# Vector engine step of the CIN kernel: placement of the layer-1 feature sum and the waits around the rotation products

A Trainium2 kernel in raw Bass, reviewed for correctness before it was run.

## The reference

~~~python
import numpy as np
import jax
import jax.numpy as jnp
def _softmax(x, axis=-1):
    return jax.nn.softmax(x, axis=axis)
def _gelu(x):
    return jax.nn.gelu(x, approximate=True)
def _silu(x):
    return jax.nn.silu(x)
def _sigmoid(x):
    return jax.nn.sigmoid(x)
def _layernorm(x, axis=-1, eps=1e-05):
    m = jnp.mean(x, axis=axis, keepdims=True)
    v = jnp.var(x, axis=axis, keepdims=True)
    return (x - m) / jnp.sqrt(v + eps)
def _scatter_add(tgt, idx, src, axis=0):
    return tgt.at[idx].add(src)
def _segment_sum(src, seg, n):
    return jax.ops.segment_sum(src, seg, n)
kernel_name = 'mk_dlrm_tower_d1_rec_r8_5099cc'
def setup_inputs(seed: int=0):
    np.random.seed(seed)
    _w = jnp.asarray
    def _rec_inputs():
        import jax
        import jax.numpy as jnp
        _tk = jax.random.key(seed)
        dense_ctx = jax.random.normal(jax.random.fold_in(_tk, 190), (1024, 16), jnp.float32)
        ids = jnp.stack([jax.random.randint(jax.random.fold_in(_tk, 200 + f), (1024,), 0, v, jnp.int32) for f, v in enumerate([125000, 125000, 125000, 1250, 1000, 1000, 12500, 12500, 1000, 12500, 1000, 1250, 12500, 1250, 1000, 1250, 1000, 12500, 12500, 12500, 12500, 1250, 1000, 1000, 1250, 1000, 1250, 1000, 1250, 1250, 1000, 1000])], axis=1)
        tbl_0 = 0.05 * jax.random.normal(jax.random.fold_in(_tk, 500 + 0), (125000, 64), jnp.float32)
        tbl_1 = 0.05 * jax.random.normal(jax.random.fold_in(_tk, 500 + 1), (125000, 64), jnp.float32)
        tbl_2 = 0.05 * jax.random.normal(jax.random.fold_in(_tk, 500 + 2), (125000, 64), jnp.float32)
        tbl_3 = 0.05 * jax.random.normal(jax.random.fold_in(_tk, 500 + 3), (1250, 64), jnp.float32)
        tbl_4 = 0.05 * jax.random.normal(jax.random.fold_in(_tk, 500 + 4), (1000, 64), jnp.float32)
        tbl_5 = 0.05 * jax.random.normal(jax.random.fold_in(_tk, 500 + 5), (1000, 64), jnp.float32)
        tbl_6 = 0.05 * jax.random.normal(jax.random.fold_in(_tk, 500 + 6), (12500, 64), jnp.float32)
        tbl_7 = 0.05 * jax.random.normal(jax.random.fold_in(_tk, 500 + 7), (12500, 64), jnp.float32)
        tbl_8 = 0.05 * jax.random.normal(jax.random.fold_in(_tk, 500 + 8), (1000, 64), jnp.float32)
        tbl_9 = 0.05 * jax.random.normal(jax.random.fold_in(_tk, 500 + 9), (12500, 64), jnp.float32)
        tbl_10 = 0.05 * jax.random.normal(jax.random.fold_in(_tk, 500 + 10), (1000, 64), jnp.float32)
        tbl_11 = 0.05 * jax.random.normal(jax.random.fold_in(_tk, 500 + 11), (1250, 64), jnp.float32)
        tbl_12 = 0.05 * jax.random.normal(jax.random.fold_in(_tk, 500 + 12), (12500, 64), jnp.float32)
        tbl_13 = 0.05 * jax.random.normal(jax.random.fold_in(_tk, 500 + 13), (1250, 64), jnp.float32)
        tbl_14 = 0.05 * jax.random.normal(jax.random.fold_in(_tk, 500 + 14), (1000, 64), jnp.float32)
        tbl_15 = 0.05 * jax.random.normal(jax.random.fold_in(_tk, 500 + 15), (1250, 64), jnp.float32)
        tbl_16 = 0.05 * jax.random.normal(jax.random.fold_in(_tk, 500 + 16), (1000, 64), jnp.float32)
        tbl_17 = 0.05 * jax.random.normal(jax.random.fold_in(_tk, 500 + 17), (12500, 64), jnp.float32)
        tbl_18 = 0.05 * jax.random.normal(jax.random.fold_in(_tk, 500 + 18), (12500, 64), jnp.float32)
        tbl_19 = 0.05 * jax.random.normal(jax.random.fold_in(_tk, 500 + 19), (12500, 64), jnp.float32)
        tbl_20 = 0.05 * jax.random.normal(jax.random.fold_in(_tk, 500 + 20), (12500, 64), jnp.float32)
        tbl_21 = 0.05 * jax.random.normal(jax.random.fold_in(_tk, 500 + 21), (1250, 64), jnp.float32)
        tbl_22 = 0.05 * jax.random.normal(jax.random.fold_in(_tk, 500 + 22), (1000, 64), jnp.float32)
        tbl_23 = 0.05 * jax.random.normal(jax.random.fold_in(_tk, 500 + 23), (1000, 64), jnp.float32)
        tbl_24 = 0.05 * jax.random.normal(jax.random.fold_in(_tk, 500 + 24), (1250, 64), jnp.float32)
        tbl_25 = 0.05 * jax.random.normal(jax.random.fold_in(_tk, 500 + 25), (1000, 64), jnp.float32)
        tbl_26 = 0.05 * jax.random.normal(jax.random.fold_in(_tk, 500 + 26), (1250, 64), jnp.float32)
        tbl_27 = 0.05 * jax.random.normal(jax.random.fold_in(_tk, 500 + 27), (1000, 64), jnp.float32)
        tbl_28 = 0.05 * jax.random.normal(jax.random.fold_in(_tk, 500 + 28), (1250, 64), jnp.float32)
        tbl_29 = 0.05 * jax.random.normal(jax.random.fold_in(_tk, 500 + 29), (1250, 64), jnp.float32)
        tbl_30 = 0.05 * jax.random.normal(jax.random.fold_in(_tk, 500 + 30), (1000, 64), jnp.float32)
        tbl_31 = 0.05 * jax.random.normal(jax.random.fold_in(_tk, 500 + 31), (1000, 64), jnp.float32)
        _rk = jax.random.fold_in(_tk, 7)
        W_top1 = 0.0693375 * jax.random.normal(jax.random.fold_in(_tk, 801), (208, 512), jnp.float32)
        W_top2 = 0.0441942 * jax.random.normal(jax.random.fold_in(_tk, 802), (512, 256), jnp.float32)
        W_top3 = 0.0625 * jax.random.normal(jax.random.fold_in(_tk, 803), (256, 1), jnp.float32)
        b_top1 = jnp.zeros((512,), jnp.float32)
        b_top2 = jnp.zeros((256,), jnp.float32)
        return (dense_ctx, ids, tbl_0, tbl_1, tbl_2, tbl_3, tbl_4, tbl_5, tbl_6, tbl_7, tbl_8, tbl_9, tbl_10, tbl_11, tbl_12, tbl_13, tbl_14, tbl_15, tbl_16, tbl_17, tbl_18, tbl_19, tbl_20, tbl_21, tbl_22, tbl_23, tbl_24, tbl_25, tbl_26, tbl_27, tbl_28, tbl_29, tbl_30, tbl_31, W_top1, b_top1, W_top2, b_top2, W_top3)
    dense_ctx, ids, tbl_0, tbl_1, tbl_2, tbl_3, tbl_4, tbl_5, tbl_6, tbl_7, tbl_8, tbl_9, tbl_10, tbl_11, tbl_12, tbl_13, tbl_14, tbl_15, tbl_16, tbl_17, tbl_18, tbl_19, tbl_20, tbl_21, tbl_22, tbl_23, tbl_24, tbl_25, tbl_26, tbl_27, tbl_28, tbl_29, tbl_30, tbl_31, W_top1, b_top1, W_top2, b_top2, W_top3 = _rec_inputs()
    def _L0_rec_setup():
        import jax, jax.numpy as jnp
        import numpy as np
        B, F_SIZE, DIM = (256, 32, 64)
        LAYER_SIZES = (128, 128)
        def _cin_forward(inputs, Ws, bs):
            batch, _, dim = inputs.shape
            x0 = inputs
            h = inputs
            finals = []
            n_layers = len(Ws)
            for i in range(n_layers):
                H = h.shape[1]
                M = x0.shape[1]
                z = jnp.einsum('bhd,bmd->bhmd', h, x0).reshape(batch, H * M, dim)
                out = jnp.einsum('bcd,oc->bod', z, Ws[i]) + bs[i][None, :, None]
                out = jax.nn.relu(out)
                size = Ws[i].shape[0]
                if i != n_layers - 1:
                    h = out[:, :size // 2, :]
                    finals.append(out[:, size // 2:, :])
                else:
                    finals.append(out)
            result = jnp.concatenate(finals, axis=1)
            return jnp.sum(result, axis=-1)
        key = jax.random.key(seed)
        k1, k2, k3 = jax.random.split(key, 3)
        inputs = jax.random.normal(k1, (B, F_SIZE, DIM), dtype=jnp.float32)
        W0 = jax.random.normal(k2, (128, F_SIZE * F_SIZE), dtype=jnp.float32) * 0.03
        b0 = jnp.zeros((128,), dtype=jnp.float32)
        W1 = jax.random.normal(k3, (128, 64 * F_SIZE), dtype=jnp.float32) * 0.03
        b1 = jnp.zeros((128,), dtype=jnp.float32)
        return {'inputs': inputs, 'W0': W0, 'b0': b0, 'W1': W1, 'b1': b1}
    _L0_rec_all = _L0_rec_setup()
    _L0_rec_in = {k: v for k, v in _L0_rec_all.items() if k in ('W0', 'b0', 'W1', 'b1')}
    del _L0_rec_all
    return {'dense_ctx': dense_ctx, 'ids': ids, 'tbl_0': tbl_0, 'tbl_1': tbl_1, 'tbl_2': tbl_2, 'tbl_3': tbl_3, 'tbl_4': tbl_4, 'tbl_5': tbl_5, 'tbl_6': tbl_6, 'tbl_7': tbl_7, 'tbl_8': tbl_8, 'tbl_9': tbl_9, 'tbl_10': tbl_10, 'tbl_11': tbl_11, 'tbl_12': tbl_12, 'tbl_13': tbl_13, 'tbl_14': tbl_14, 'tbl_15': tbl_15, 'tbl_16': tbl_16, 'tbl_17': tbl_17, 'tbl_18': tbl_18, 'tbl_19': tbl_19, 'tbl_20': tbl_20, 'tbl_21': tbl_21, 'tbl_22': tbl_22, 'tbl_23': tbl_23, 'tbl_24': tbl_24, 'tbl_25': tbl_25, 'tbl_26': tbl_26, 'tbl_27': tbl_27, 'tbl_28': tbl_28, 'tbl_29': tbl_29, 'tbl_30': tbl_30, 'tbl_31': tbl_31, 'W_top1': W_top1, 'b_top1': b_top1, 'W_top2': W_top2, 'b_top2': b_top2, 'W_top3': W_top3, 'L0_rec_W0': _L0_rec_in['W0'], 'L0_rec_b0': _L0_rec_in['b0'], 'L0_rec_W1': _L0_rec_in['W1'], 'L0_rec_b1': _L0_rec_in['b1']}
def reference(dense_ctx, ids, tbl_0, tbl_1, tbl_2, tbl_3, tbl_4, tbl_5, tbl_6, tbl_7, tbl_8, tbl_9, tbl_10, tbl_11, tbl_12, tbl_13, tbl_14, tbl_15, tbl_16, tbl_17, tbl_18, tbl_19, tbl_20, tbl_21, tbl_22, tbl_23, tbl_24, tbl_25, tbl_26, tbl_27, tbl_28, tbl_29, tbl_30, tbl_31, W_top1, b_top1, W_top2, b_top2, W_top3, L0_rec_W0, L0_rec_b0, L0_rec_W1, L0_rec_b1):
    import jax
    import jax.numpy as jnp
    def _L0_rec_ref(inputs, W0, b0, W1, b1):
        import jax, jax.numpy as jnp
        import numpy as np
        B, F_SIZE, DIM = (256, 32, 64)
        LAYER_SIZES = (128, 128)
        def _cin_forward(inputs, Ws, bs):
            batch, _, dim = inputs.shape
            x0 = inputs
            h = inputs
            finals = []
            n_layers = len(Ws)
            for i in range(n_layers):
                H = h.shape[1]
                M = x0.shape[1]
                z = jnp.einsum('bhd,bmd->bhmd', h, x0).reshape(batch, H * M, dim)
                out = jnp.einsum('bcd,oc->bod', z, Ws[i]) + bs[i][None, :, None]
                out = jax.nn.relu(out)
                size = Ws[i].shape[0]
                if i != n_layers - 1:
                    h = out[:, :size // 2, :]
                    finals.append(out[:, size // 2:, :])
                else:
                    finals.append(out)
            result = jnp.concatenate(finals, axis=1)
            return jnp.sum(result, axis=-1)
        return _cin_forward(inputs, (W0, W1), (b0, b1))
    e = jnp.stack([tbl_0[ids[:, 0]], tbl_1[ids[:, 1]], tbl_2[ids[:, 2]], tbl_3[ids[:, 3]], tbl_4[ids[:, 4]], tbl_5[ids[:, 5]], tbl_6[ids[:, 6]], tbl_7[ids[:, 7]], tbl_8[ids[:, 8]], tbl_9[ids[:, 9]], tbl_10[ids[:, 10]], tbl_11[ids[:, 11]], tbl_12[ids[:, 12]], tbl_13[ids[:, 13]], tbl_14[ids[:, 14]], tbl_15[ids[:, 15]], tbl_16[ids[:, 16]], tbl_17[ids[:, 17]], tbl_18[ids[:, 18]], tbl_19[ids[:, 19]], tbl_20[ids[:, 20]], tbl_21[ids[:, 21]], tbl_22[ids[:, 22]], tbl_23[ids[:, 23]], tbl_24[ids[:, 24]], tbl_25[ids[:, 25]], tbl_26[ids[:, 26]], tbl_27[ids[:, 27]], tbl_28[ids[:, 28]], tbl_29[ids[:, 29]], tbl_30[ids[:, 30]], tbl_31[ids[:, 31]]], axis=1)
    z = _L0_rec_ref(e, L0_rec_W0, L0_rec_b0, L0_rec_W1, L0_rec_b1)
    z = z.reshape(z.shape[0], -1)
    h = jnp.concatenate([z, dense_ctx], axis=1)
    h = jnp.maximum(h @ W_top1 + b_top1, 0.0)
    h = jnp.maximum(h @ W_top2 + b_top2, 0.0)
    y = h @ W_top3
    return y
_drawn_inputs = setup_inputs
def setup_inputs(seed=0):
    import zlib
    import numpy as np
    out = dict(_drawn_inputs(seed))
    spreads = {'b_top1': (0.0, 2.0),
     'b_top2': (0.0, 2.0),
     'L0_rec_b0': (0.0, 0.1),
     'L0_rec_b1': (0.0, 0.568)}
    factors = {'tbl_0': 8.0,
     'tbl_1': 8.0,
     'tbl_2': 8.0,
     'tbl_3': 8.0,
     'tbl_4': 8.0,
     'tbl_5': 8.0,
     'tbl_6': 8.0,
     'tbl_7': 8.0,
     'tbl_8': 8.0,
     'tbl_9': 8.0,
     'tbl_10': 8.0,
     'tbl_11': 8.0,
     'tbl_12': 8.0,
     'tbl_13': 8.0,
     'tbl_14': 8.0,
     'tbl_15': 8.0,
     'tbl_16': 8.0,
     'tbl_17': 8.0,
     'tbl_18': 8.0,
     'tbl_19': 8.0,
     'tbl_20': 8.0,
     'tbl_21': 8.0,
     'tbl_22': 8.0,
     'tbl_23': 8.0,
     'tbl_24': 8.0,
     'tbl_25': 8.0,
     'tbl_26': 8.0,
     'tbl_27': 8.0,
     'tbl_28': 8.0,
     'tbl_29': 8.0,
     'tbl_30': 8.0,
     'tbl_31': 8.0,
     'L0_rec_W0': 8.0,
     'L0_rec_W1': 7.693,
     'dense_ctx': 8.0}
    for name, (base, spread) in spreads.items():
        noise = np.random.default_rng([zlib.crc32(name.encode()), seed]).standard_normal(out[name].shape)
        drawn = base * np.exp(spread * noise) if base else spread * noise
        out[name] = jnp.asarray(drawn.astype(out[name].dtype))
    for name, factor in factors.items():
        out[name] = (out[name] * factor).astype(out[name].dtype)
    return out
~~~

## The kernel before

This version passed the check below.

~~~python
import numpy as np
import concourse.bass as bass
from concourse import mybir
from contextlib import ExitStack
F32 = mybir.dt.float32
F32R = mybir.dt.float32r
I32 = mybir.dt.int32
ALU = mybir.AluOpType
ACT = mybir.ActivationFunctionType
AX = mybir.AxisListType
P = 128
BATCH, FIELDS, DIM, DENSE = 1024, 32, 64, 16
OUT = 128
HID = OUT // 2
QUADS = P // FIELDS
QUAD_ORDER = (0, 2, 1, 3)
ROWS = 16
COLS = ROWS * DIM
BLOCKS = BATCH // ROWS
HALVES = 2
SC = COLS // HALVES
SROWS = ROWS // HALVES
STEPS = BLOCKS * HALVES
LAST = STEPS - 1
BODY = 4
ITERS = STEPS // BODY
LEFT = FIELDS // 2
HBLKS = HID // FIELDS
ROTS = FIELDS // QUADS
LOW = ROTS // 2
GATHERS = FIELDS * ROWS // P
GROUP = P // ROWS
AHEAD = 3
WRITTEN = 16 * 2 * GATHERS
PITCH = BATCH * DIM + 1024
H1, H2 = 512, 256
C1, C2 = H1 // P, H2 // P
MN = BATCH // SC
P1, P2, P3, P4 = (0, 0), (0, LOW), (1, LOW), (1, 0)
def tiles(p, a, b):
    first = p[0] * ROTS + p[1]
    return slice(first + a, first + b)
SPLITS = (tiles(P1, 0, 4), tiles(P2, 0, 4), tiles(P3, 0, 2), tiles(P4, 0, 2))
SIZES = (4, 4, 2, 2)
FIRST = (0, 4, 8, 10)
NSPLIT = sum(SIZES)
WHOLE3, WHOLE4 = tiles(P3, 2, 4), tiles(P4, 2, 4)
def cin_mlp(nc, ids, first_row, tables, dense_t, w0_first, w0_second, w0l_first, w0l_second, w1, b0, b1,
            w_top1, b_top1, w_top2, b_top2, w_top3, y):
    ctx = ExitStack()
    with ctx:
        def sb(name, shape, dt=F32):
            return ctx.enter_context(nc.sbuf_tensor(name, shape, dt))
        def pb(name, shape):
            return ctx.enter_context(nc.psum_tensor(name, shape, F32))
        def sem(name):
            return ctx.enter_context(nc.semaphore(name))
        fields_dram = nc.dram_tensor("fields_dram", (2 * FIELDS, PITCH), F32).ap()
        ids_sb = sb("ids_sb", [P, BLOCKS * GATHERS], I32)
        first_row_sb = sb("first_row_sb", [P, GATHERS], I32)
        idx = [sb(f"idx{b}", [P, GATHERS], I32) for b in range(2)]
        emb = [sb(f"emb{b}", [P, GATHERS, DIM]) for b in range(2)]
        rot_low = [sb(f"rot_low{b}", [P, LOW, SC]) for b in range(4)]
        rot_high = [sb(f"rot_high{b}", [P, LOW, SC]) for b in range(2)]
        xrep = sb("xrep", [P, COLS])
        prod = [sb(f"prod{k}", [P, LOW, SC]) for k in range(4)]
        prod4 = sb("prod4", [P, 2, SC])
        zh = [sb(f"zh{u}", [P, SIZES[u], SC], F32R) for u in range(4)]
        zl = [sb(f"zl{u}", [P, SIZES[u], SC], F32R) for u in range(4)]
        left_x = sb("left_x", [P, SC])
        left_y = sb("left_y", [P, SC])
        left_parts = sb("left_parts", [P, SC], F32R)
        relu0 = sb("relu0", [P, SC])
        relu1 = sb("relu1", [P, SC])
        w0_sb = sb("w0_sb", [P, LOW, OUT])
        w0b_sb = sb("w0b_sb", [P, LOW, OUT])
        w0l_sb = sb("w0l_sb", [P, HALVES, OUT])
        w0lb_sb = sb("w0lb_sb", [P, HALVES, OUT])
        w0l_parts = sb("w0l_parts", [P, HALVES, OUT], F32R)
        w1_sb = sb("w1_sb", [P, HBLKS * ROTS, OUT])
        w1h = sb("w1h", [P, NSPLIT, OUT], F32R)
        w1l = sb("w1l", [P, NSPLIT, OUT], F32R)
        b0_sb = sb("b0_sb", [P, 1])
        b1_sb = sb("b1_sb", [P, 1])
        wt1_sb = sb("wt1_sb", [P, 2, H1])
        bt1_sb = sb("bt1_sb", [P, C1])
        wt2_sb = sb("wt2_sb", [P, C1, H2])
        bt2_sb = sb("bt2_sb", [P, C2])
        wt3_sb = sb("wt3_sb", [P, C2])
        sums0 = sb("sums0", [P, BATCH // 2])
        feat0 = sb("feat0", [P, BATCH])
        feat1 = sb("feat1", [P, BATCH])
        h1_sb = prod
        h2_sb = rot_low[:C2]
        y_sb = xrep
        out0 = pb("out0", [P, SC])
        out1 = pb("out1", [P, SC])
        hrep = [pb(f"hrep{j}", [P, SC]) for j in range(HBLKS)]
        xr = pb("xr", [P, SC])
        lz = pb("lz", [P, SC])
        z4 = pb("z4", [P, 2, SC])
        banks = [t[:, :] for t in (out0, out1, hrep[0], hrep[1], xr, lz)] + [z4[:, 0, :], z4[:, 1, :]]
        ids_loaded = sem("ids_loaded")
        idx_made = sem("idx_made")
        gather_started = sem("gather_started")
        gathered = [sem(f"gathered{b}") for b in range(2)]
        scratch_written = [sem(f"scratch_written{b}") for b in range(2)]
        xrep_loaded = sem("xrep_loaded")
        left_x_loaded = sem("left_x_loaded")
        left_y_loaded = sem("left_y_loaded")
        rot_low_loaded = [sem(f"rot_low_loaded{b}") for b in range(4)]
        rot_high_loaded = [sem(f"rot_high_loaded{b}") for b in range(2)]
        w0_loaded = sem("w0_loaded")
        w1_loaded = sem("w1_loaded")
        bias_loaded = sem("bias_loaded")
        top_loaded = sem("top_loaded")
        w0_folded = sem("w0_folded")
        w0l_rounded = sem("w0l_rounded")
        w0l_split = sem("w0l_split")
        w1_rounded = sem("w1_rounded")
        w1_split = sem("w1_split")
        zeroed = sem("zeroed")
        xr_copied = sem("xr_copied")
        x_made = sem("x_made")
        p1_made = sem("p1_made")
        p2_made = sem("p2_made")
        p3_made = sem("p3_made")
        z4_made = sem("z4_made")
        p4_made = sem("p4_made")
        zh_made = [sem(f"zh_made{u}") for u in range(4)]
        zl_made = [sem(f"zl_made{u}") for u in range(4)]
        split_used = [sem(f"split_used{u}") for u in range(4)]
        whole3_used = sem("whole3_used")
        whole4_used = sem("whole4_used")
        l0_done = sem("l0_done")
        hrep0_made = sem("hrep0_made")
        hrep1_made = sem("hrep1_made")
        relu0_made = sem("relu0_made")
        relu1_made = sem("relu1_made")
        sum0_made = sem("sum0_made")
        sum1_made = sem("sum1_made")
        left_copied = sem("left_copied")
        left_made = sem("left_made")
        left_rounded = sem("left_rounded")
        left_split = sem("left_split")
        feat0_made = sem("feat0_made")
        h1_done = sem("h1_done")
        h1_made = sem("h1_made")
        h2_done = sem("h2_done")
        h2_made = sem("h2_made")
        y_done = sem("y_done")
        y_made = sem("y_made")
        y_stored = sem("y_stored")
        block = ctx.enter_context(nc.Block())
        def known(i):
            return isinstance(i, int)
        def is_past(i, c, m):
            return not known(i) or BODY * i + c > m
        def is_up_to(i, c, m):
            return not known(i) or BODY * i + c <= m
        @block.gpsimd
        def _(pool):
            def number_rows(n, b):
                pool.tensor_tensor(idx[b][:, :], ids_sb[:, bass.ds(n * GATHERS, GATHERS)], first_row_sb[:, :],
                                   ALU.add).then_inc(idx_made, 1)
            def gather(b, g):
                pool.indirect_dma_start(
                    out=emb[b][:, g, :], out_offset=None, in_=tables,
                    in_offset=bass.IndirectOffsetOnAxis(ap=idx[b][:, g:g + 1], axis=0),
                ).then_inc(gathered[b], 16)
            def gathers(i, c):
                n, b = i * 2 + c // 2 + AHEAD, (c // 2 + AHEAD) % 2
                if c % 2 == 0:
                    pool.wait_ge(idx_made, n + 1)
                    pool.sem_inc(gather_started, 1)
                for g in range(c % 2 * 2, c % 2 * 2 + 2):
                    gather(b, g)
            def low_part(m, u, product):
                pool.wait_ge(zh_made[u], m + 1)
                if not known(m) or m > 0:
                    pool.wait_ge(split_used[u], m)
                pool.tensor_tensor(zl[u][:, :, :], product[:, 0:SIZES[u], :], zh[u][:, :, :].bitcast(F32),
                                   ALU.subtract).then_inc(zl_made[u], 1)
            def step(i, c):
                m = i * BODY + c
                if is_up_to(i, c, LAST - 2 * AHEAD):
                    gathers(i, c)
                low_part(m, 0, prod[1])
                low_part(m, 1, prod[2])
                low_part(m, 2, prod[3])
                if c % 2 and is_up_to(i, c, LAST - 2 * AHEAD - 2):
                    n, b = i * 2 + c // 2 + AHEAD + 1, (c // 2 + AHEAD + 1) % 2
                    pool.wait_ge(scratch_written[b], (i + (c // 2 + AHEAD + 1) // 2) * WRITTEN)
                    number_rows(n, b)
            pool.wait_ge(ids_loaded, 32)
            for n in range(AHEAD):
                if n >= 2:
                    pool.wait_ge(scratch_written[n % 2], WRITTEN)
                number_rows(n, n % 2)
                pool.wait_ge(idx_made, n + 1)
                for g in range(GATHERS):
                    gather(n % 2, g)
            pool.wait_ge(scratch_written[AHEAD % 2], AHEAD // 2 * WRITTEN)
            number_rows(AHEAD, AHEAD % 2)
            for c in range(BODY):
                step(0, c)
            with pool.Fori(1, ITERS - 2) as i:
                for c in range(BODY):
                    step(i, c)
            for k in (ITERS - 2, ITERS - 1):
                for c in range(BODY):
                    step(k, c)
        @block.sync
        def _(sp):
            def write_scratch(n, b, nth):
                sp.wait_ge(gathered[b], nth * (16 * GATHERS))
                for g in range(GATHERS):
                    for c in range(2):
                        row = c * FIELDS + g * GROUP
                        sp.dma_start(
                            fields_dram[row:row + GROUP, bass.ds(n * COLS, COLS)].rearrange("f (r d) -> r f d", d=DIM),
                            emb[b][:, g, :]).then_inc(scratch_written[b], 16)
            def load_rotations(m, high, tile, loaded):
                for q in QUAD_ORDER:
                    first = high * LOW * QUADS + q
                    rows = fields_dram[first:first + FIELDS, bass.ds(m * SC, SC)]
                    src = bass.AP(tensor=rows.tensor, offset=rows.offset,
                                  ap=[[PITCH, FIELDS], [QUADS * PITCH, LOW], [1, SC]])
                    sp.dma_start(tile[q * FIELDS:(q + 1) * FIELDS, :, :], src).then_inc(loaded, 16)
            def load_low(m, b):
                load_rotations(m, 0, rot_low[b], rot_low_loaded[b])
            def load_high(m, b):
                load_rotations(m, 1, rot_high[b], rot_high_loaded[b])
            def load_xrep(n):
                for q in QUAD_ORDER:
                    sp.dma_start(xrep[q * FIELDS:(q + 1) * FIELDS, :],
                                 fields_dram[0:FIELDS, bass.ds(n * COLS, COLS)]).then_inc(xrep_loaded, 16)
            def load_left(n, tile, row, loaded):
                for q in QUAD_ORDER:
                    sp.dma_start(tile[q * FIELDS:(q + 1) * FIELDS, :],
                                 fields_dram[row:row + LEFT, bass.ds(n * COLS, COLS)].rearrange(
                                     "i (h c) -> i h c", h=HALVES)).then_inc(loaded, 16)
            def step(i, c):
                m = i * BODY + c
                if c % HALVES and is_up_to(i, c, LAST - 4):
                    n, b = i * 2 + (c + 3) // 2, (c + 3) // 2 % 2
                    sp.wait_ge(scratch_written[b], (i + (c + 3) // 4 + 1) * WRITTEN)
                    sp.wait_ge(xr_copied, m + 3)
                    load_xrep(n)
                    sp.wait_ge(left_copied, n)
                    load_left(n, left_x, 0, left_x_loaded)
                    sp.wait_ge(left_made, n)
                    load_left(n, left_y, LEFT, left_y_loaded)
                if is_up_to(i, c, LAST - 2):
                    sp.wait_ge(p3_made, m + 1)
                    load_high(m + 2, c % 2)
                if is_up_to(i, c, LAST - 4):
                    b = (c // 2) % 2
                    if c % 2 == 0:
                        sp.wait_ge(scratch_written[b], (i + (c // 2 + 2) // 2 + 1) * WRITTEN)
                    sp.wait_ge(p4_made, m + 1)
                    load_low(m + 4, c)
                if c % HALVES and is_up_to(i, c, LAST - 6):
                    n, b = i * 2 + c // 2 + AHEAD, (c // 2 + AHEAD) % 2
                    write_scratch(n, b, i + (c // 2 + AHEAD) // 2 + 1)
            sp.dma_start(ids_sb[:, :], ids).then_inc(ids_loaded, 16)
            sp.dma_start(first_row_sb[:, :], first_row).then_inc(ids_loaded, 16)
            write_scratch(0, 0, 1)
            sp.wait_ge(scratch_written[0], WRITTEN)
            load_xrep(0)
            load_low(0, 0)
            load_left(0, left_x, 0, left_x_loaded)
            load_left(0, left_y, LEFT, left_y_loaded)
            load_low(1, 1)
            load_high(0, 0)
            write_scratch(1, 1, 1)
            load_high(1, 1)
            sp.wait_ge(scratch_written[1], WRITTEN)
            sp.wait_ge(xr_copied, 2)
            load_xrep(1)
            sp.wait_ge(left_copied, 1)
            load_left(1, left_x, 0, left_x_loaded)
            sp.wait_ge(left_made, 1)
            load_left(1, left_y, LEFT, left_y_loaded)
            load_low(2, 2)
            load_low(3, 3)
            write_scratch(2, 0, 2)
            for c in range(BODY):
                step(0, c)
            with sp.Fori(1, ITERS - 2) as i:
                for c in range(BODY):
                    step(i, c)
            for k in (ITERS - 2, ITERS - 1):
                for c in range(BODY):
                    step(k, c)
            sp.wait_ge(y_made, MN)
            sp.dma_start(y.rearrange("b o -> o b"), y_sb[0:1, :]).then_inc(y_stored, 16)
            sp.wait_ge(y_stored, 16)
        @block.scalar
        def _(act):
            def copy_x(m, c):
                if c == 0:
                    act.wait_ge(xrep_loaded, (m // 2 + 1) * (16 * QUADS) if known(m) else m * (8 * QUADS) + 16 * QUADS)
                if is_past(m, 0, 0) if not known(m) else m > 0:
                    act.wait_ge(x_made, m)
                act.activation(xr[:, :], xrep[:, c * SC:(c + 1) * SC], ACT.Copy).then_inc(xr_copied, 1)
            def copy_left(n):
                act.wait_ge(left_x_loaded, (n + 1) * (16 * QUADS))
                if not known(n) or n > 0:
                    act.wait_ge(left_split, n)
                act.activation(lz[:, :], left_x[:, :], ACT.Copy).then_inc(left_copied, 1)
            def round_left(n):
                act.wait_ge(left_made, n + 1)
                if not known(n) or n > 0:
                    act.wait_ge(l0_done, n * 2)
                act.activation(left_parts[:, :], lz[:, :], ACT.Copy).then_inc(left_rounded, 1)
            def round_split(m, u, made, product):
                act.wait_ge(made, m + 1)
                if not known(m) or m > 0:
                    act.wait_ge(split_used[u], m)
                act.activation(zh[u][:, :, :], product, ACT.Copy).then_inc(zh_made[u], 1)
            def finish_l1(m):
                act.wait_ge(split_used[3], m + 1)
                if not known(m) or m > 0:
                    act.wait_ge(sum1_made, m)
                act.activation(relu1[:, :], out1[:, :], ACT.Relu, bias=b1_sb[:, :]).then_inc(relu1_made, 1)
            def replicate_h(m, j, made):
                rows = HID if j == 0 else FIELDS
                for c in range(P // rows):
                    to = slice(c * rows, (c + 1) * rows)
                    h = slice(0, HID) if j == 0 else slice((c + j) % HBLKS * FIELDS, ((c + j) % HBLKS + 1) * FIELDS)
                    op = act.activation(hrep[j][to, :], out0[h, :], ACT.Relu, bias=b0_sb[h, :])
                op.then_inc(made, 1)
            def replicate_h0(m):
                act.wait_ge(l0_done, m + 1)
                if not known(m) or m > 0:
                    act.wait_ge(p2_made, m)
                replicate_h(m, 0, hrep0_made)
            def replicate_h1(m):
                if not known(m) or m > 0:
                    act.wait_ge(p4_made, m)
                replicate_h(m, 1, hrep1_made)
            def finish_l0(m, b, pair):
                if b == 0 and (not known(pair) or pair > 0):
                    act.wait_ge(sum0_made, pair)
                act.activation(relu0[b * HID:(b + 1) * HID, :], out0[HID:P, :], ACT.Relu,
                               bias=b0_sb[HID:P, :]).then_inc(relu0_made, 1)
            def step(i, c):
                m = i * BODY + c
                b = c % HALVES
                if is_up_to(i, c, LAST - 2):
                    copy_x(m + 2, b)
                if b == 0 and is_up_to(i, c, LAST - 2):
                    copy_left(i * 2 + (c + 2) // 2)
                if b == 1 and is_up_to(i, c, LAST - 1):
                    round_left(i * 2 + (c + 1) // 2)
                round_split(m, 0, p1_made, prod[1][:, :, :])
                if is_past(i, c, 0):
                    finish_l1(m - 1)
                round_split(m, 1, p2_made, prod[2][:, :, :])
                round_split(m, 2, p3_made, prod[3][:, 0:SIZES[2], :])
                if is_up_to(i, c, LAST - 1):
                    replicate_h0(m + 1)
                    finish_l0(m + 1, 1 - b, i * 2 + (c + 1) // 2)
                round_split(m, 3, z4_made, z4[:, :, :])
                if is_up_to(i, c, LAST - 1):
                    replicate_h1(m + 1)
            act.dma_start(w0_sb[:, :, :], w0_first).then_inc(w0_loaded, 16)
            act.dma_start(w0b_sb[:, :, :], w0_second).then_inc(w0_loaded, 16)
            act.dma_start(w0l_sb[:, :, :], w0l_first).then_inc(w0_loaded, 16)
            act.dma_start(w0lb_sb[:, :, :], w0l_second).then_inc(w0_loaded, 16)
            act.dma_start(b0_sb[:, :], b0).then_inc(bias_loaded, 16)
            act.dma_start(b1_sb[:, :], b1).then_inc(bias_loaded, 16)
            act.dma_start(w1_sb[:, :, :], w1).then_inc(w1_loaded, 16)
            act.wait_ge(w0_folded, 4)
            act.activation(w0l_parts[:, :, :], w0l_sb[:, :, :], ACT.Copy).then_inc(w0l_rounded, 1)
            act.wait_ge(w1_loaded, 16)
            for u in range(4):
                act.activation(w1h[:, FIRST[u]:FIRST[u] + SIZES[u], :], w1_sb[:, SPLITS[u], :],
                               ACT.Copy).then_inc(w1_rounded, 1)
            act.wait_ge(bias_loaded, 32)
            copy_x(0, 0)
            copy_left(0)
            copy_x(1, 1)
            round_left(0)
            replicate_h0(0)
            finish_l0(0, 0, 0)
            replicate_h1(0)
            for c in range(BODY):
                step(0, c)
            act.wait_ge(zeroed, 1)
            act.dma_start(feat0[0:DENSE, :], dense_t).then_inc(top_loaded, 16)
            act.dma_start(wt1_sb[:, :, :], w_top1).then_inc(top_loaded, 16)
            act.dma_start(bt1_sb[:, :], b_top1).then_inc(top_loaded, 16)
            act.dma_start(wt2_sb[:, :, :], w_top2).then_inc(top_loaded, 16)
            act.dma_start(bt2_sb[:, :], b_top2).then_inc(top_loaded, 16)
            act.dma_start(wt3_sb[:, :], w_top3).then_inc(top_loaded, 16)
            with act.Fori(1, ITERS - 1) as i:
                for c in range(BODY):
                    step(i, c)
            for c in range(BODY):
                step(ITERS - 1, c)
            act.wait_ge(sum0_made, BLOCKS)
            to = feat0[HID:P, :].rearrange("p (m b r) -> p b m r", b=HALVES, r=SROWS)
            for b in range(HALVES):
                act.activation(to[:, b], sums0[b * HID:(b + 1) * HID, :].rearrange("p (m r) -> p m r", r=SROWS),
                               ACT.Copy).then_inc(feat0_made, 1)
            finish_l1(LAST)
            act.wait_ge(top_loaded, 96)
            for j in range(C1 * MN):
                c, half = j // MN, j % MN
                act.wait_ge(h1_done, j + 1)
                act.activation(h1_sb[c][:, half, :], banks[j], ACT.Relu, bias=bt1_sb[:, c:c + 1]).then_inc(h1_made, 1)
            for j in range(C2 * MN):
                c, half = j // MN, j % MN
                act.wait_ge(h2_done, j + 1)
                act.activation(h2_sb[c][:, half, :], banks[j], ACT.Relu, bias=bt2_sb[:, c:c + 1]).then_inc(h2_made, 1)
            for half in range(MN):
                act.wait_ge(y_done, half + 1)
                act.activation(y_sb[0:1, half * SC:(half + 1) * SC], banks[C2 * MN + half][0:1, :],
                               ACT.Copy).then_inc(y_made, 1)
        @block.vector
        def _(dve):
            def repeated(ap, times):
                return ap[:, :].unsqueeze(1).broadcast_to([P, times, SC])
            def products_l0(m, c, nth):
                dve.wait_ge(xr_copied, m + 1)
                dve.wait_ge(rot_low_loaded[c], nth * (16 * QUADS))
                if not known(m) or m > 0:
                    dve.wait_ge(l0_done, m)
                nc.vector.tensor_tensor(prod[0][:, :, :], repeated(xr, LOW), rot_low[c][:, :, :],
                                        ALU.mult).then_inc(x_made, 1)
            def left_products(n):
                dve.wait_ge(left_copied, n + 1)
                dve.wait_ge(left_y_loaded, (n + 1) * (16 * QUADS))
                nc.vector.tensor_tensor(lz[:, :], lz[:, :], left_y[:, :], ALU.mult).then_inc(left_made, 1)
            def left_low(n):
                dve.wait_ge(left_rounded, n + 1)
                nc.vector.tensor_tensor(left_parts[HID:P, :], lz[HID:P, :], left_parts[HID:P, :].bitcast(F32),
                                        ALU.subtract).then_inc(left_split, 1)
            def low_part4(m):
                dve.wait_ge(zh_made[3], m + 1)
                if not known(m) or m > 0:
                    dve.wait_ge(split_used[3], m)
                nc.vector.tensor_tensor(zl[3][:, :, :], z4[:, :, :], zh[3][:, :, :].bitcast(F32),
                                        ALU.subtract).then_inc(zl_made[3], 1)
            def sum_l0(pair):
                dve.wait_ge(relu0_made, (pair + 1) * 2)
                nc.vector.tensor_reduce(sums0[:, bass.ds(pair * SROWS, SROWS)],
                                        relu0[:, :].rearrange("p (r d) -> p r d", d=DIM),
                                        AX.X, ALU.add).then_inc(sum0_made, 1)
            def sum_l1(m):
                dve.wait_ge(relu1_made, m + 1)
                nc.vector.tensor_reduce(feat1[:, bass.ds(m * SROWS, SROWS)],
                                        relu1[:, :].rearrange("p (r d) -> p r d", d=DIM),
                                        AX.X, ALU.add).then_inc(sum1_made, 1)
            def step(i, c):
                m = i * BODY + c
                b = c % HALVES
                later = not known(m) or m > 0
                low = rot_low[c]
                high = rot_high[b]
                if is_up_to(i, c, LAST - 1):
                    products_l0(m + 1, (c + 1) % 4, i + (c + 1) // 4 + 1)
                if b == 1 and is_up_to(i, c, LAST - 1):
                    left_products(i * 2 + (c + 1) // 2)
                if later:
                    low_part4(m - 1)
                dve.wait_ge(hrep0_made, m + 1)
                if later:
                    dve.wait_ge(zl_made[0], m)
                nc.vector.tensor_tensor(prod[1][:, :, :], repeated(hrep[0], LOW), low[:, :, :],
                                        ALU.mult).then_inc(p1_made, 1)
                if b == 1:
                    if is_up_to(i, c, LAST - 1):
                        left_low(i * 2 + (c + 1) // 2)
                    sum_l0(i * 2 + c // 2)
                dve.wait_ge(rot_high_loaded[b], (i * 2 + c // 2 + 1) * (16 * QUADS))
                if later:
                    dve.wait_ge(zl_made[1], m)
                nc.vector.tensor_tensor(prod[2][:, :, :], repeated(hrep[0], LOW), high[:, :, :],
                                        ALU.mult).then_inc(p2_made, 1)
                if later:
                    sum_l1(m - 1)
                dve.wait_ge(hrep1_made, m + 1)
                if later:
                    dve.wait_ge(zl_made[2], m)
                    dve.wait_ge(whole3_used, m)
                nc.vector.tensor_tensor(prod[3][:, :, :], repeated(hrep[1], LOW), high[:, :, :],
                                        ALU.mult).then_inc(p3_made, 1)
                nc.vector.tensor_tensor(z4[:, :, :], repeated(hrep[1], 2), low[:, 0:2, :], ALU.mult).then_inc(z4_made, 1)
                if later:
                    dve.wait_ge(whole4_used, m)
                nc.vector.tensor_tensor(prod4[:, :, :], repeated(hrep[1], 2), low[:, 2:4, :],
                                        ALU.mult).then_inc(p4_made, 1)
            nc.vector.memset(feat0[:, :], 0.0).then_inc(zeroed, 1)
            dve.wait_ge(w0_loaded, 64)
            for rows, k in ((slice(FIELDS, HID), slice(0, 1)), (slice(HID, P), slice(0, 1)), (slice(0, P), slice(1, LOW))):
                nc.vector.tensor_tensor(w0_sb[rows, k, :], w0_sb[rows, k, :], w0b_sb[rows, k, :],
                                        ALU.add).then_inc(w0_folded, 1)
            nc.vector.tensor_tensor(w0l_sb[:, :, :], w0l_sb[:, :, :], w0lb_sb[:, :, :], ALU.add).then_inc(w0_folded, 1)
            dve.wait_ge(w0l_rounded, 1)
            for q in (1, 3):
                rows = slice(q * FIELDS, (q + 1) * FIELDS)
                nc.vector.tensor_tensor(w0l_parts[rows, :, :], w0l_sb[rows, :, :],
                                        w0l_parts[rows, :, :].bitcast(F32), ALU.subtract).then_inc(w0l_split, 1)
            for u in range(4):
                part = slice(FIRST[u], FIRST[u] + SIZES[u])
                dve.wait_ge(w1_rounded, u + 1)
                nc.vector.tensor_tensor(w1l[:, part, :], w1_sb[:, SPLITS[u], :], w1h[:, part, :].bitcast(F32),
                                        ALU.subtract).then_inc(w1_split, 1)
            products_l0(0, 0, 1)
            left_products(0)
            left_low(0)
            for c in range(BODY):
                step(0, c)
            with dve.Fori(1, ITERS - 1) as i:
                for c in range(BODY):
                    step(i, c)
            for c in range(BODY):
                step(ITERS - 1, c)
            low_part4(LAST)
            sum_l1(LAST)
        @block.tensor
        def _(pe):
            def matmuls_l0(m, half, n):
                pe.wait_ge(x_made, m + 1)
                if not known(m) or m > 0:
                    pe.wait_ge(hrep1_made, m)
                    pe.wait_ge(relu0_made, m)
                for t in range(LOW):
                    nc.tensor.matmul(out0[:, :], w0_sb[:, t, :], prod[0][:, t, :], start=t == 0, stop=False)
                pe.wait_ge(left_split, n + 1)
                nc.tensor.matmul(out0[:, :], w0l_parts[:, half, :], left_parts[:, :],
                                 start=False, stop=True).then_inc(l0_done, 1)
            def whole(tiles, product, used, start):
                for t in range(2):
                    mm = nc.tensor.matmul(out1[:, :], w1_sb[:, tiles.start + t, :], product[:, t, :],
                                          start=start and t == 0, stop=False)
                mm.then_inc(used, 1)
            def split(m, u, stop):
                pe.wait_ge(zl_made[u], m + 1)
                for t in range(SIZES[u]):
                    k = FIRST[u] + t
                    for part, (w, z) in enumerate(((w1h, zh[u]), (w1l, zh[u]), (w1h, zl[u]))):
                        mm = nc.tensor.matmul(out1[:, :], w[:, k, :], z[:, t, :], start=False,
                                              stop=stop and t == SIZES[u] - 1 and part == 2)
                mm.then_inc(split_used[u], 1)
            def step(i, c):
                m = i * BODY + c
                if is_past(i, c, 0):
                    split(m - 1, 1, False)
                    split(m - 1, 2, False)
                    split(m - 1, 3, True)
                if is_up_to(i, c, LAST - 1):
                    matmuls_l0(m + 1, (c + 1) % HALVES, i * 2 + (c + 1) // 2)
                pe.wait_ge(p3_made, m + 1)
                if is_past(i, c, 0):
                    pe.wait_ge(relu1_made, m)
                whole(WHOLE3, prod[3][:, 2:4, :], whole3_used, True)
                pe.wait_ge(p4_made, m + 1)
                whole(WHOLE4, prod4, whole4_used, False)
                split(m, 0, False)
            pe.wait_ge(w0_folded, 4)
            pe.wait_ge(w0l_split, 2)
            matmuls_l0(0, 0, 0)
            pe.wait_ge(w1_split, 4)
            for c in range(BODY):
                step(0, c)
            with pe.Fori(1, ITERS - 1) as i:
                for c in range(BODY):
                    step(i, c)
            for c in range(BODY):
                step(ITERS - 1, c)
            split(LAST, 1, False)
            split(LAST, 2, False)
            split(LAST, 3, True)
            pe.wait_ge(top_loaded, 96)
            pe.wait_ge(feat0_made, 2)
            pe.wait_ge(sum1_made, STEPS)
            for c in range(C1):
                for half in range(MN):
                    cols = slice(half * SC, (half + 1) * SC)
                    for k, feat in enumerate((feat0, feat1)):
                        mm = nc.tensor.matmul(banks[c * MN + half], wt1_sb[:, k, c * P:(c + 1) * P], feat[:, cols],
                                              start=k == 0, stop=k == 1)
                    mm.then_inc(h1_done, 1)
            pe.wait_ge(h1_made, C1 * MN)
            for c in range(C2):
                for half in range(MN):
                    for k in range(C1):
                        mm = nc.tensor.matmul(banks[c * MN + half], wt2_sb[:, k, c * P:(c + 1) * P],
                                              h1_sb[k][:, half, :], start=k == 0, stop=k == C1 - 1)
                    mm.then_inc(h2_done, 1)
            pe.wait_ge(h2_made, C2 * MN)
            for half in range(MN):
                for k in range(C2):
                    mm = nc.tensor.matmul(banks[C2 * MN + half][0:1, :], wt3_sb[:, k:k + 1], h2_sb[k][:, half, :],
                                          start=k == 0, stop=k == C2 - 1)
                mm.then_inc(y_done, 1)
def lay_out(inputs):
    a = {name: np.asarray(v) for name, v in inputs.items()}
    i = np.arange(FIELDS)
    w0 = a["L0_rec_W0"].reshape(OUT, FIELDS, FIELDS)
    w1 = a["L0_rec_W1"].reshape(OUT, HID, FIELDS)
    first = np.stack([w0[:, i, (i + r) % FIELDS].T for r in range(LEFT + 1)])
    second = np.stack([w0[:, (i + r) % FIELDS, i].T for r in range(LEFT + 1)])
    w1r = np.stack([np.stack([w1[:, j * FIELDS + i, (i + r) % FIELDS].T for j in range(HBLKS)])
                    for r in range(FIELDS)])
    w1r = w1r.reshape(ROTS, QUADS, HBLKS, FIELDS, OUT)
    w1q = np.stack([np.stack([w1r[:, q, (q + j) % HBLKS] for j in range(HBLKS)])
                    for q in range(QUADS)])
    full = lambda w: w[:LEFT].reshape(LOW, P, OUT).transpose(1, 0, 2)
    def left(w):
        t = np.zeros((QUADS, LEFT, HALVES, HALVES, OUT), w.dtype)
        for half in range(HALVES):
            t[:, :, half, half, :] = w[LEFT, :LEFT]
        return t.reshape(P, HALVES, OUT)
    stacked = [a[f"tbl_{f}"] for f in range(FIELDS)]
    first_row = np.array([sum(t.shape[0] for t in stacked[:f]) for f in range(FIELDS)], np.int32)
    top1 = a["W_top1"]
    pad = np.zeros((HID - DENSE, H1), top1.dtype)
    tile0 = np.concatenate([top1[HID + OUT:], pad, top1[:HID]])
    return {
        "ids": a["ids"].reshape(BLOCKS, ROWS, GATHERS, GROUP).transpose(1, 3, 0, 2).reshape(P, BLOCKS * GATHERS),
        "first_row": np.tile(first_row.reshape(GATHERS, GROUP).T, (ROWS, 1)),
        "dense_t": a["dense_ctx"].T,
        "w0_first": full(first), "w0_second": full(second),
        "w0l_first": left(first), "w0l_second": left(second),
        "w1": w1q.transpose(0, 3, 1, 2, 4).reshape(P, HBLKS * ROTS, OUT),
        "b0": a["L0_rec_b0"].reshape(P, 1), "b1": a["L0_rec_b1"].reshape(P, 1),
        "w_top1": np.stack([tile0, top1[HID:HID + OUT]], axis=1),
        "b_top1": a["b_top1"].reshape(C1, P).T,
        "w_top2": a["W_top2"].reshape(C1, P, H2).transpose(1, 0, 2),
        "b_top2": a["b_top2"].reshape(C2, P).T,
        "w_top3": a["W_top3"].reshape(C2, P).T,
        "tables": np.concatenate(stacked),
    }
def kernel(**inputs):
    import concourse.bacc as bacc
    from concourse.bass_utils import run_bass_kernel_spmd
    nc = bacc.Bacc("TRN2", target_bir_lowering=False, num_devices=1)
    arrays, aps = {}, {}
    for name, a in lay_out(inputs).items():
        a = np.ascontiguousarray(a)
        arrays[f"in_{name}"] = a
        aps[name] = nc.dram_tensor(f"in_{name}", a.shape, mybir.dt.from_np(a.dtype), kind="ExternalInput").ap()
    y = nc.dram_tensor("out_y", (BATCH, 1), F32, kind="ExternalOutput").ap()
    cin_mlp(nc, y=y, **aps)
    r = run_bass_kernel_spmd(nc, [arrays], core_ids=[0])
    return r.results[0]["out_y"]
~~~

## The change

The layer-1 row sum of the previous step, `sum_l1(m - 1)`, moves from between the second and third products to the end of the vector engine's step. The products that feed TensorE and ScalarE (`prod[3]`, `z4`, `prod4`) are then issued without waiting for ScalarE to finish `relu1`. The ordering of the new `z4` write behind the last read of the old `z4`, which the earlier wait gave indirectly, is now stated by a wait on `zl_made[3]`.

~~~diff
--- before.py
+++ after.py
@@ -479,21 +479,23 @@
                 if later:
                     dve.wait_ge(zl_made[1], m)
                 nc.vector.tensor_tensor(prod[2][:, :, :], repeated(hrep[0], LOW), high[:, :, :],
                                         ALU.mult).then_inc(p2_made, 1)
-                if later:
-                    sum_l1(m - 1)
                 dve.wait_ge(hrep1_made, m + 1)
                 if later:
                     dve.wait_ge(zl_made[2], m)
                     dve.wait_ge(whole3_used, m)
                 nc.vector.tensor_tensor(prod[3][:, :, :], repeated(hrep[1], LOW), high[:, :, :],
                                         ALU.mult).then_inc(p3_made, 1)
+                if later:
+                    dve.wait_ge(zl_made[3], m)
                 nc.vector.tensor_tensor(z4[:, :, :], repeated(hrep[1], 2), low[:, 0:2, :], ALU.mult).then_inc(z4_made, 1)
                 if later:
                     dve.wait_ge(whole4_used, m)
                 nc.vector.tensor_tensor(prod4[:, :, :], repeated(hrep[1], 2), low[:, 2:4, :],
                                         ALU.mult).then_inc(p4_made, 1)
+                if later:
+                    sum_l1(m - 1)
             nc.vector.memset(feat0[:, :], 0.0).then_inc(zeroed, 1)
             dve.wait_ge(w0_loaded, 64)
             for rows, k in ((slice(FIELDS, HID), slice(0, 1)), (slice(HID, P), slice(0, 1)), (slice(0, P), slice(1, LOW))):
                 nc.vector.tensor_tensor(w0_sb[rows, k, :], w0_sb[rows, k, :], w0b_sb[rows, k, :],
~~~

## The check

The check is the build for the chip, then a run in the instruction-level simulator with its race detector on. The run must end, and the outputs must be finite and agree with the reference within bounds. The ways it can end:

A. it passes
B. a data race: two accesses to the same memory (SBUF, PSUM or DRAM) that nothing orders, a PSUM bank conflict among them
C. a semaphore race: a wait that different increments can meet, or an increment or clear that is not ordered with a wait and can change what the wait sees
D. deadlock or hang: instructions wait on each other for ever, whether the build finds the cycle, the simulator stops, or the run times out
E. NaN or inf turns up in an output or on the way
F. wrong values: finite, but they differ from the reference by more than the check allows
G. a read of memory that was never written or still holds another tile's data, or an access out of bounds
H. the build refuses the kernel: no space, an operand or instruction that the hardware rules do not allow, or a check of the builder such as low-precision accumulation
I. the chip stops the program with an error

## The review, before the run

`sum_l1(m - 1)` begins with `dve.wait_ge(relu1_made, m)`. In the old place that wait also put `prod[3]`, `z4` and `prod4` of step m behind three things: ScalarE's `finish_l1(m - 1)`, TensorE's `split(m - 1, 3, True)`, and everything those imply. Only these three writes and the signals `p3_made`, `z4_made` and `p4_made` lose that order. DVE still cannot enter step m+1 before `relu1_made` reaches m.

**`z4` (two PSUM banks), least trusted.** Its readers for step m-1 are ScalarE's `round_split(m - 1, 3, ...)` and DVE's own `low_part4(m - 1)`.
- The ScalarE read is closed by `dve.wait_ge(zh_made[3], m + 1)` inside `low_part4(m - 1)`, which resolves to at least m and runs early in step m.
- The DVE read was covered by the chain `zl_made[3]`, `split_used[3]`, `relu1_made`. The Trainium skill's page "VectorE: DVE Perf Modes" warns that back-to-back order on this engine is not a visibility fence, so program order alone would be weak here.
- The new `dve.wait_ge(zl_made[3], m)` closes it. `low_part4` has run for 0..m-1, so the count reaches exactly m, and the increment is earlier in the same step. The wait can be met and cannot be met early.
- After the new write, ScalarE reads on `z4_made`. DVE touches the banks again only in `low_part4(m)`, after `zh_made[3]`. ScalarE and DVE share the `z4` banks, in an order kept by `z4_made` and `zh_made[3]`.

**`prod[3]`.** ScalarE and Pool read tiles 0:2, and `zl_made[2] >= m` covers both because Pool first waits `zh_made[2]`. TensorE reads tiles 2:4, and `whole3_used >= m` covers it. Both waits remain.

**`prod4`.** The only reader is `whole(WHOLE4, ...)`, covered by `whole4_used >= m`.

**`hrep[1]`.** It is read after `hrep1_made >= m + 1`. ScalarE rewrites it only after `p4_made`.

**`relu1`.** ScalarE's `finish_l1(m - 1)` waits `sum1_made >= m - 1`, so the sum of m-2 has finished reading. The sum of m-1 waits `relu1_made >= m`.

**`out1`.** TensorE's `whole(..., True)` still has its own `pe.wait_ge(relu1_made, m)`, so an earlier `p3_made` does not let it overwrite the bank.

**SP.** An earlier `p3_made` or `p4_made` releases `load_high` and `load_low`, and what stands behind them on SP. `rot_high` and `rot_low` are read by DVE alone in the steps, and those reads precede the signals. `xrep`, `left_x` and `left_y` have their own waits (`xr_copied`, `left_copied`, `left_made`). Each scratch block has its own columns.

**Deadlock.** At the end of step m DVE waits for `finish_l1(m - 1)`, which needs:
- `round_split(m, 0)`: `p1_made >= m + 1`, issued earlier in step m, and `split_used[0] >= m` from TensorE step m-1.
- `copy_x(m + 2)`: `x_made >= m + 2`, from the start of DVE step m.
- `round_left` on odd steps: `left_made` from step m's `left_products`.
- `split_used[3] >= m`: `low_part4(m - 1)` from DVE step m, plus Pool's parts of step m-1.
- `sum1_made >= m - 1`: the end of DVE step m-1.

Nothing in the list comes after the waiting instruction, so no cycle exists. SP and Pool do not use `sum1_made`.

**Counts.** There are 128 steps. `sum_l1` runs for m = 1..127 plus the tail `sum_l1(LAST)`, which is 128. TensorE waits `sum1_made >= STEPS`. `relu1_made` also totals 128. Step 0 skips both moved parts through `later`. In the `Fori` trips `later` is true, and the wait takes the same symbolic m as its neighbours.

**Other same-engine hazards on DVE.** `zl[3]` is ordered by `split_used[3]`, `prod[0]` by `l0_done`, and `prod[1]` and `prod[2]` by `zl_made[0]` and `zl_made[1]`. `feat1` columns are disjoint. None leaned on the moved wait.

**Tail.** `low_part4(LAST)` and `sum_l1(LAST)` still come last. The MLP's reuse of `banks`, `prod` and `rot_low` stays behind `sum1_made`.

**Build and numerics.** No shape, dtype, operand or operation changes. Each `feat1` column gets the same reduction over the same data. The remaining doubt is some hidden order through the old wait that this list misses.

Chances: A 0.93, B 0.03, C 0.01, D 0.015, E 0.002, F 0.005, G 0.002, H 0.005, I 0.001.
Forecast: A

## The result

The version passed the check. It also gave the right result on a Trainium2 chip.

## An earlier try

An earlier version of this change failed with a data race:

~~~text
RaceCondition: Single-core race (core 0)
WRITE(z4) without proper synchronization with prior op READ(z4) which is DVE instruction #23, but this WRITE is only synchronized with DVE instructions through #22.
Prior Instruction I-1474 : DVE TensorTensor wait:S[zh_made3]>=1 out=[dt.float32r@zl3_set:[[1024, 128], [1, 1024]]] in=[dt.float32@z4_set:[[1024, 128], [1, 1024]], dt.float32@zh3_set:[[1024, 128], [1, 1024]]] op=AluOpType.subtract  update:S[zl_made3]++1
Current Instruction I-1489 : DVE TensorTensor out=[dt.float32@z4_set:[[1024, 128], [1, 1024]]] in=[dt.float32@hrep1_set:[[512, 128], [0, 2], [1, 512]], dt.float32@rot_low1_set:[[2048, 128], [1, 1024]]] op=AluOpType.mult  update:S[z4_made]++1
~~~

From that version to this one:

~~~diff
--- before.py
+++ after.py
@@ -486,6 +486,8 @@
                     dve.wait_ge(whole3_used, m)
                 nc.vector.tensor_tensor(prod[3][:, :, :], repeated(hrep[1], LOW), high[:, :, :],
                                         ALU.mult).then_inc(p3_made, 1)
+                if later:
+                    dve.wait_ge(zl_made[3], m)
                 nc.vector.tensor_tensor(z4[:, :, :], repeated(hrep[1], 2), low[:, 0:2, :], ALU.mult).then_inc(z4_made, 1)
                 if later:
                     dve.wait_ge(whole4_used, m)
~~~

## Which parts matter

Each of these was run through the same check:

- the change without its part at lines 483 to 484 (from `if later:`) of the kernel before: failed with a data race ("RaceCondition: Single-core race (core 0) / WRITE(feat1) without proper synchronization with prior op WRITE(feat1) which is DVE instruction #28, but this WRITE is only synchronized with DVE instructions through #24. / Prior Instruction I-1486 : DVE TensorReduce wait:S[relu1_made]>=1 out=[dt.float32@feat1_set:[[1024, 128], [1, 8]]] in=[dt.float32@relu1_set:[[512, 128], [64, 8], [1, 64]]] op=AluOpType.add axis=AxisListType.X  update:S[sum1_made]++1")
- the change without its part at lines 491 to 491 (from `nc.vector.tensor_tensor(z4[:, :, :], repeated(hrep[1], 2), low[:, 0:2,`) of the kernel before: failed with a data race ("RaceCondition: Single-core race (core 0) / WRITE(z4) without proper synchronization with prior op READ(z4) which is DVE instruction #23, but this WRITE is only synchronized with DVE instructions through #22. / Prior Instruction I-1474 : DVE TensorTensor wait:S[zh_made3]>=1 out=[dt.float32r@zl3_set:[[1024, 128], [1, 1024]]] in=[dt.float32@z4_set:[[1024, 128], [1, 1024]], dt.float32@zh3_set:[[1024, 128], [1, 1024]]] op=AluOpType.subtract  update:S[zl_made3]++1")
- the change without its part at lines 496 to 496 (from `nc.vector.memset(feat0[:, :], 0.0).then_inc(zeroed, 1)`) of the kernel before: deadlocked ("DeadlockException: Deadlock detected! / simulate(): machine quiescent with 41 timeline(s) still parked — deadlock: /   core 0 I-1063: parked on SemWait { wait: SyncWait { sync_type: semaphore, id: 153, ant_name: Some("sum1_made"), wait_mode: sem_ge_imm, wait_value: Some(1), wait_reg: None }, receive_overhead_ns: 8 }")

## Why

The change moves `sum_l1(m - 1)` behind the last product of the step and states one order that its wait used to give.

**`z4`.** DVE reads it in `low_part4(m - 1)`, early in step m, and overwrites it later in the same step.
- In the kernel before, the wait `relu1_made >= m` inside `sum_l1(m - 1)` stood between the two. ScalarE's `finish_l1(m - 1)` waits `split_used[3] >= m`. TensorE raises that after `split(m - 1, 3, True)`, which waits `zl_made[3] >= m`. `low_part4(m - 1)` raises `zl_made[3]` to m, so the old order came through two other engines.
- The earlier try moved the sum without replacing that order, and it raced. The prior read waits `S[zh_made3]>=1`, which makes it `low_part4(0)`. The write reads `rot_low1_set`, which steps 1, 5, 9 and so on use; ordered no further than #22, it is the one in step 1.
- The detector ordered that write behind DVE instructions through #22, and the read is #23. By count, #22 is `left_products(1)`, whose completion returns through `left_made`, `left_rounded` and `left_low(1)`.
- Now `dve.wait_ge(zl_made[3], m)` names the reader's own signal. The run without this line is the earlier try's code again and gives the same race, so this version does not pass the check without it.

The value is exact. At the wait `low_part4` has been issued for 0..m-1, which gives m increments. Waiting for `m + 1` would need `low_part4(m)`, which stands later on the same engine, so DVE would hang (not run). Waiting for `m - 1` would leave the newest read uncovered (not run).

ScalarE's read of `z4` in `round_split(m - 1, 3, ...)` is closed by `dve.wait_ge(zh_made[3], m + 1)` in `low_part4(m - 1)`, where that function's m is one less.

**`relu1` and `sum1_made`.** ScalarE's `finish_l1(m)` stands in ScalarE's step m+1 (for `LAST`, after the steps) and, for m > 0, waits `sum1_made >= m`. The sum that meets it is `sum_l1(m - 1)`, at the end of DVE's step m.

The run without the added sum shows what depends on it. `sum1_made >= 1` is the wait of `finish_l1(1)`, in ScalarE's step 2 ahead of `round_split(2, 3, ...)`. The one increment left is `sum_l1(LAST)`, after all DVE steps. DVE cannot get there: by count, `low_part4(2)` in its step 3 waits `zh_made[3] >= 3`, which ScalarE raises only after `finish_l1(1)`. The message gives the semaphore and value of the ScalarE wait; the DVE end is read from the code.

**`feat1`.** Each column block is meant to be summed once. The run that kept the old sum beside the new one raced on two writes of `feat1`. The prior write is #28, and the second was ordered only through #24. By count, #24 is the `prod[1]` product of step 1, which ScalarE's `round_split(1, 0, ...)` awaits before `finish_l1(0)`. In the final version the blocks are disjoint.

**`prod[3]`, `prod4`, `out1`.** None relied on the moved wait. `zl_made[2]`, `whole3_used` and `whole4_used` guard the products. TensorE keeps its own `pe.wait_ge(relu1_made, m)` before it restarts `out1`.

**Not settled.** No timing is shown, so whether the move saves time is open. Each failing run is shown with one report, so it does not show whether other accesses also lost their order there. The passing run closes that only for the final version.

## On a chip

The version also gave the right result on a Trainium2 chip, which is one observation. What the chip would do without the new wait was not run: the Trainium skill's page "VectorE: DVE Perf Modes" reports stale same-engine reads after writes, while the race here is a write after a read, so nothing shown says whether the values would change.

## The review in hindsight

The forecast was right. The step that decided it is the `z4` entry: it recovered the indirect chain "`zl_made[3]`, `split_used[3]`, `relu1_made`" and then counted that "the count reaches exactly m, and the increment is earlier in the same step". The earlier try and the run without that wait, which are the same code, confirm that this was the order at stake.

Two flaws are real, though neither changed the result. The review rested the weakness of program order on a skill page whose measurements are of reads after writes, whereas the `z4` case is a write after a read. Its deadlock list is also incomplete. Before `finish_l1(m - 1)`, ScalarE's `round_left` also waits on `l0_done`, and `copy_x` and `copy_left` wait on `xrep_loaded`, `left_x_loaded` and `left_split`. "Nothing in the list comes after the waiting instruction" therefore did not cover every wait. The missing ones also lead back to instructions ahead of the moved sum, and the run ended.

## What to carry to other kernels

When a wait is moved later, list every access and signal that now comes before it and ask which earlier accesses were ordered only through that wait, those by the same engine included. The race detector here did not accept program order on one engine for a write after a read; a wait on the reader's own completion signal closed it. Count the new threshold against the increments that stand before it in code order. Check also that a moved instruction and its signal still occur as often as the waits count on: here a duplicate of the sum raced and its omission deadlocked.
